# Multi-head cross-attention in direct Bass with five hand-synchronised engine programs: split-float32r scores, centred keys, and a per-batch software pipeline

A Trainium2 kernel in raw Bass, reviewed for correctness before it was run.

## The reference

~~~python
import numpy as np
import jax
import jax.numpy as jnp
def _softmax(x, axis=-1):
    return jax.nn.softmax(x, axis=axis)
def _gelu(x):
    return jax.nn.gelu(x, approximate=True)
def _silu(x):
    return jax.nn.silu(x)
def _sigmoid(x):
    return jax.nn.sigmoid(x)
def _layernorm(x, axis=-1, eps=1e-05):
    m = jnp.mean(x, axis=axis, keepdims=True)
    v = jnp.var(x, axis=axis, keepdims=True)
    return (x - m) / jnp.sqrt(v + eps)
def _scatter_add(tgt, idx, src, axis=0):
    return tgt.at[idx].add(src)
def _segment_sum(src, seg, n):
    return jax.ops.segment_sum(src, seg, n)
kernel_name = 'mk_xattn_seq_d1_seqx_r8_1af5b7'
def setup_inputs(seed: int=0):
    np.random.seed(seed)
    _w = jnp.asarray
    def _rec_inputs():
        import jax
        import jax.numpy as jnp
        _rk = jax.random.key(seed)
        x = -0.0002928 + 1 * jax.random.normal(jax.random.fold_in(_rk, 1), (16, 100, 128), jnp.float32)
        _lenS = 100 - jax.random.randint(jax.random.fold_in(_rk, 7), (16,), 0, max(1, 100 // 4) + 1, jnp.int32)
        _lenS2 = 1444 - jax.random.randint(jax.random.fold_in(_rk, 8), (16,), 0, max(1, 1444 // 4) + 1, jnp.int32)
        _ctx_1024P = jax.random.normal(jax.random.fold_in(_rk, 11), (16, 16, 128), jnp.float32)
        _ctx_1024c = jax.random.dirichlet(jax.random.fold_in(_rk, 511), 0.3 * jnp.ones((16,), jnp.float32), (16, 1444))
        _ctx_1024t = jnp.einsum('bsk,bkd->bsd', _ctx_1024c, _ctx_1024P)
        _ctx_1024t = _ctx_1024t * jax.lax.rsqrt(jnp.mean(jnp.square(_ctx_1024t)) + 1e-12) * 0.953939
        ctx_1024 = -1.39393e-06 + 0.999914 * (_ctx_1024t + 0.3 * jax.random.normal(jax.random.fold_in(_rk, 611), (16, 1444, 128), jnp.float32))
        return (x, ctx_1024)
    x, ctx_1024 = _rec_inputs()
    def _L0_xattn_setup():
        import jax, jax.numpy as jnp
        import numpy as np
        NUM_HEADS = 16
        NEG = jnp.float32(-2 ** 32 + 1)
        key = jax.random.key(seed)
        ks = jax.random.split(key, 6)
        B, S, D = (2, 256, 128)
        init = (2.0 / (D + D)) ** 0.5
        return {'queries': jax.random.normal(ks[0], (B, S, D), jnp.float32), 'keys': jax.random.normal(ks[1], (B, S, D), jnp.float32), 'values': jax.random.normal(ks[2], (B, S, D), jnp.float32), 'Wq': jax.random.normal(ks[3], (D, D), jnp.float32) * init, 'bq': jnp.zeros((D,), jnp.float32), 'Wk': jax.random.normal(ks[4], (D, D), jnp.float32) * init, 'bk': jnp.zeros((D,), jnp.float32), 'Wv': jax.random.normal(ks[5], (D, D), jnp.float32) * init, 'bv': jnp.zeros((D,), jnp.float32)}
    _L0_xattn_all = _L0_xattn_setup()
    _L0_xattn_in = {k: v for k, v in _L0_xattn_all.items() if k in ('Wq', 'bq', 'Wk', 'bk', 'Wv', 'bv')}
    del _L0_xattn_all
    return {'x': x, 'ctx_1024': ctx_1024, 'L0_xattn_Wq': _L0_xattn_in['Wq'], 'L0_xattn_bq': _L0_xattn_in['bq'], 'L0_xattn_Wk': _L0_xattn_in['Wk'], 'L0_xattn_bk': _L0_xattn_in['bk'], 'L0_xattn_Wv': _L0_xattn_in['Wv'], 'L0_xattn_bv': _L0_xattn_in['bv']}
def reference(x, ctx_1024, L0_xattn_Wq, L0_xattn_bq, L0_xattn_Wk, L0_xattn_bk, L0_xattn_Wv, L0_xattn_bv):
    import jax
    import jax.numpy as jnp
    def _L0_xattn_ref(queries, keys, values, Wq, bq, Wk, bk, Wv, bv):
        import jax, jax.numpy as jnp
        import numpy as np
        NUM_HEADS = 16
        NEG = jnp.float32(-2 ** 32 + 1)
        H = NUM_HEADS
        B, Sq, D = queries.shape
        Sk = keys.shape[1]
        dh = D // H
        Q = jax.nn.relu(queries @ Wq + bq)
        K = jax.nn.relu(keys @ Wk + bk)
        V = jax.nn.relu(values @ Wv + bv)
        Qh = Q.reshape(B, Sq, H, dh).transpose(2, 0, 1, 3)
        Kh = K.reshape(B, Sk, H, dh).transpose(2, 0, 1, 3)
        Vh = V.reshape(B, Sk, H, dh).transpose(2, 0, 1, 3)
        scale = jnp.float32(1.0 / dh ** 0.5)
        scores = jnp.einsum('hbqd,hbkd->hbqk', Qh, Kh) * scale
        key_mask = jnp.sign(jnp.abs(jnp.sum(jax.lax.stop_gradient(keys), axis=-1)))
        scores = jnp.where(key_mask[None, :, None, :] == 0.0, NEG, scores)
        attn = jax.nn.softmax(scores, axis=-1)
        q_mask = jnp.sign(jnp.abs(jnp.sum(jax.lax.stop_gradient(queries), axis=-1)))
        attn = attn * q_mask[None, :, :, None]
        out = jnp.einsum('hbqk,hbkd->hbqd', attn, Vh)
        out = out.transpose(1, 2, 0, 3).reshape(B, Sq, D)
        return out + queries
    x = _L0_xattn_ref(x, ctx_1024, ctx_1024, L0_xattn_Wq, L0_xattn_bq, L0_xattn_Wk, L0_xattn_bk, L0_xattn_Wv, L0_xattn_bv)
    return x
_drawn_inputs = setup_inputs
def setup_inputs(seed=0):
    import zlib
    import numpy as np
    out = dict(_drawn_inputs(seed))
    spreads = {'L0_xattn_bq': (0.0, 0.8), 'L0_xattn_bk': (0.0, 2.0), 'L0_xattn_bv': (0.0, 0.1)}
    factors = {}
    for name, (base, spread) in spreads.items():
        noise = np.random.default_rng([zlib.crc32(name.encode()), seed]).standard_normal(out[name].shape)
        drawn = base * np.exp(spread * noise) if base else spread * noise
        out[name] = jnp.asarray(drawn.astype(out[name].dtype))
    for name, factor in factors.items():
        out[name] = (out[name] * factor).astype(out[name].dtype)
    return out
~~~

## The kernel

A first version; none has passed the check yet.

The kernel computes sixteen-head cross-attention for sixteen batches, overlapping key loading, projection, scores, exponentials, value products and output normalisation across batches. Keys are centred by their per-feature maximum, so the ReLU'd queries give non-positive scores and a fixed exponent shift replaces a row maximum. Queries and keys are split into float32r high and low parts, replicated over four partition slots, so one 128-deep matmul sums all four partial products. A keep column beside the values supplies the softmax denominator and removes padded keys.

~~~python
from contextlib import ExitStack
import concourse.bass as bass
from concourse import mybir
F32 = mybir.dt.float32
F32R = mybir.dt.float32r
I32 = mybir.dt.int32
ALU = mybir.AluOpType
ACT = mybir.ActivationFunctionType
AX = mybir.AxisListType
P = 128
BANK = 512
SLOTS = 4
HEADS = 16
QUAD = 4
PAIR = 2
VCOLS = 32
SCORE_SLOTS = 3
PROB_SLOTS = 4
LEAD = 2
SHIFT = 40.0
BOUND_LIMIT = 100.0
NEG = float(2 ** 32)
def attention(
    nc: bass.Bass,
    x: bass.AP,
    xT: bass.AP,
    ctxT: bass.AP,
    Wq: bass.AP,
    bq: bass.AP,
    Wk: bass.AP,
    bk: bass.AP,
    Wv: bass.AP,
    bv: bass.AP,
    out: bass.AP,
):
    B, SQ, D = x.shape
    SK = ctxT.shape[2]
    DH = D // HEADS
    SCALE = 1.0 / DH ** 0.5
    KT = -(-SK // P)
    SKP = KT * P
    QUADS = HEADS // QUAD
    PAIRS = HEADS // PAIR
    HALVES = 2
    HALF_PAIRS = PAIRS // HALVES
    HALF_QUADS = QUADS // HALVES
    UNITS = KT * HALVES
    QCOLS = QUAD * SQ
    PCOLS = PAIR * SQ
    VW = D + 1
    VGROUP = 3
    VGROUPS = KT // VGROUP
    KCHUNKS = SKP // BANK
    QB = 4
    assert D == P and DH * QUAD == 32 and VGROUP * VW <= BANK and HALF_PAIRS * VCOLS == P
    assert UNITS % SCORE_SLOTS == 0 and UNITS % PROB_SLOTS == 0 and B % 2 == 0 and B % QB == 0
    assert QB * SQ <= BANK and QCOLS <= BANK and HALVES * PCOLS <= BANK
    REPLICAS = SLOTS * QUADS
    ctx = ExitStack()
    with ctx:
        def sb(name, shape, dt=F32):
            return ctx.enter_context(nc.sbuf_tensor(name, shape, dt))
        def sem(name):
            return ctx.enter_context(nc.semaphore(name))
        wq_sb = sb("wq_sb", [P, D])
        wk_sb = sb("wk_sb", [P, D])
        wv_sb = sb("wv_sb", [P, VW])
        bq_sb = sb("bq_sb", [P, 1])
        bk_sb = sb("bk_sb", [P, 1])
        bv_sb = sb("bv_sb", [P, D])
        ident = sb("ident", [P, P])
        blockmask = sb("blockmask", [P, QUAD])
        shift_sb = sb("shift_sb", [P, 1])
        keyT = sb("keyT", [P, 2, SKP])
        queryT = sb("queryT", [P, B * SQ])
        query_rep = sb("query_rep", [P, QUADS, B * SQ], F32R)
        query_bd = sb("query_bd", [P, 2, QUADS, QCOLS], F32R)
        k_raw = sb("k_raw", [P, SKP])
        k_cent = sb("k_cent", [P, SKP])
        k_high = sb("k_high", [P, SKP], F32R)
        k_low = sb("k_low", [P, SKP], F32R)
        k_parts = sb("k_parts", [P, 2, QUADS, SKP], F32R)
        k_chunk_max = sb("k_chunk_max", [P, KCHUNKS + 1])
        k_max = sb("k_max", [P, 2])
        v_biased = sb("v_biased", [P, 2, VGROUP, D])
        keep = sb("keep", [P, KT])
        values = sb("values", [P, 2, KT, PAIRS, VCOLS])
        probs = sb("probs", [P, PROB_SLOTS, HALF_QUADS, QCOLS])
        o_sb = sb("o_sb", [P, HALVES * PCOLS])
        inv_den = sb("inv_den", [SQ, HALVES * PAIR, HALF_PAIRS])
        o_norm = sb("o_norm", [SQ, D])
        x_sb = sb("x_sb", [SQ, B, D])
        q_sum = sb("q_sum", [SQ, B])
        q_mask = sb("q_mask", [SQ, B])
        out_sb = sb("out_sb", [SQ, B, D])
        q_max = sb("q_max", [P, B])
        xT_sb = probs[:].rearrange("p a b c -> p (a b c)")[:, 0:B * SQ]
        q_high = probs[:].rearrange("p a b c -> p (a b c)")[:, B * SQ:2 * B * SQ]
        q_low = values[:, 1].rearrange("p a b c -> p (a b c)")[:, 0:B * SQ]
        scores_ps = ctx.enter_context(nc.psum_tensor("scores_ps", [P, SCORE_SLOTS, HALF_QUADS, BANK], F32))
        o_ps = ctx.enter_context(nc.psum_tensor("o_ps", [P, BANK], F32))
        work_ps = ctx.enter_context(nc.psum_tensor("work_ps", [P, BANK], F32))
        xT_loaded = sem("xT_loaded")
        wq_loaded = sem("wq_loaded")
        wk_loaded = sem("wk_loaded")
        wv_loaded = sem("wv_loaded")
        x_loaded = sem("x_loaded")
        key_loaded = sem("key_loaded")
        pads_zeroed = sem("pads_zeroed")
        consts_ready = sem("consts_ready")
        values_zeroed = sem("values_zeroed")
        ident_ready = sem("ident_ready")
        mask_step = sem("mask_step")
        q_projected = sem("q_projected")
        q_relued = sem("q_relued")
        q_split = sem("q_split")
        q_replicated = sem("q_replicated")
        q_masked = sem("q_masked")
        work_filled = sem("work_filled")
        work_free = sem("work_free")
        k_max_ready = sem("k_max_ready")
        k_high_ready = sem("k_high_ready")
        k_cent_ready = sem("k_cent_ready")
        k_low_ready = sem("k_low_ready")
        k_replicated = sem("k_replicated")
        qbd_ready = sem("qbd_ready")
        keep_ready = sem("keep_ready")
        v_ready = sem("v_ready")
        scores_ready = sem("scores_ready")
        probs_ready = sem("probs_ready")
        pv_done = sem("pv_done")
        o_copied = sem("o_copied")
        den_inverted = sem("den_inverted")
        o_half_normed = sem("o_half_normed")
        out_ready = sem("out_ready")
        out_stored = sem("out_stored")
        WORKS = KCHUNKS + VGROUPS
        def works_before(b):
            return WORKS if isinstance(b, int) and b == 0 else (WORKS + 1) * b + WORKS - 1
        def pairs_loop(eng, first, last, body):
            with nc.Fori(0, (last - first) // 2, engines=[eng.engine], hint_back_edge=True) as i:
                for k in range(2):
                    body(first + k + 2 * i, (first + k) % 2)
        block = ctx.enter_context(nc.Block())
        @block.sync
        def _(sp):
            def load_keys(b, parity):
                sp.dma_start(keyT[:, parity, 0:SK], ctxT[b] if isinstance(b, int) else
                             ctxT[bass.ds(b, 1)].rearrange("a d k -> (a d) k")).then_inc(key_loaded, 16)
            def replicate(parity, source, slots, done):
                for t in range(QUADS):
                    for s in slots:
                        sp.dma_start(k_parts[32 * s:32 * s + 32, parity, t, :].bitcast(F32),
                                     source[32 * t:32 * t + 32, :].bitcast(F32)).then_inc(done, 16)
            def spread_keys(b, parity):
                sp.wait_ge(k_high_ready, b + 1)
                replicate(parity, k_high, (0, 2), k_replicated)
                sp.wait_ge(k_low_ready, b + 1)
                replicate(parity, k_low, (1, 3), k_replicated)
            def store(b):
                sp.wait_ge(out_ready, b + 1)
                dst = out[b] if isinstance(b, int) else out[bass.ds(b, 1)].rearrange("a q d -> (a q) d")
                src = out_sb[:, b, :] if isinstance(b, int) else \
                    out_sb[:, bass.ds(b, 1), :].rearrange("q a d -> q (a d)")
                sp.dma_start(dst, src).then_inc(out_stored, 16)
            load_keys(0, 0)
            sp.dma_start(wk_sb[:], Wk).then_inc(wk_loaded, 16)
            sp.dma_start(bk_sb[:], bk).then_inc(wk_loaded, 16)
            sp.dma_start(xT_sb.rearrange("p (b q) -> p b q", b=B), xT).then_inc(xT_loaded, 16)
            sp.dma_start(wq_sb[:], Wq).then_inc(wq_loaded, 16)
            sp.dma_start(bq_sb[:], bq).then_inc(wq_loaded, 16)
            sp.dma_start(wv_sb[:, 0:D], Wv).then_inc(wv_loaded, 16)
            sp.dma_start(bv_sb[:], bv.to_broadcast([P, D])).then_inc(wv_loaded, 16)
            load_keys(1, 1)
            sp.dma_start(x_sb[:], x.rearrange("b q d -> q b d")).then_inc(x_loaded, 16)
            spread_keys(0, 0)
            def batch(b, parity, more=True, before=True):
                if more:
                    sp.wait_ge(work_free, works_before(b))
                    load_keys(b + 2, parity)
                if before:
                    sp.wait_ge(scores_ready, UNITS * b)
                spread_keys(b + 1, 1 - parity)
                if before:
                    store(b - 1)
            batch(0, 0, before=False)
            pairs_loop(sp, 1, B - 3, batch)
            batch(B - 3, (B - 3) % 2)
            batch(B - 2, (B - 2) % 2, more=False)
            store(B - 2)
            store(B - 1)
            sp.wait_ge(out_stored, 16 * B)
        @block.gpsimd
        def _(pool):
            nc.gpsimd.memset(keyT[:, :, SK:SKP], 0.0).then_inc(pads_zeroed, 1)
            nc.gpsimd.memset(wv_sb[:, D:VW], 1.0).then_inc(pads_zeroed, 1)
            nc.gpsimd.memset(shift_sb[:], SHIFT).then_inc(consts_ready, 1)
            nc.gpsimd.memset(values[:, 0], 0.0).then_inc(values_zeroed, 1)
            nc.gpsimd.memset(blockmask[:], 1.0).then_inc(mask_step, 1)
            pool.wait_ge(mask_step, 1)
            for s in range(SLOTS):
                part = blockmask[32 * s:32 * s + 32, :]
                nc.gpsimd.affine_select(out=part, in_=part, compare_op=ALU.is_ge, fill=0.0, base=0,
                                        pattern=[[-DH, QUAD]], channel_multiplier=1).then_inc(mask_step, 1)
            pool.wait_ge(mask_step, 1 + SLOTS)
            for s in range(SLOTS):
                part = blockmask[32 * s:32 * s + 32, :]
                nc.gpsimd.affine_select(out=part, in_=part, compare_op=ALU.is_ge, fill=0.0, base=DH - 1,
                                        pattern=[[DH, QUAD]], channel_multiplier=-1).then_inc(mask_step, 1)
            pool.wait_ge(mask_step, 1 + 2 * SLOTS)
            nc.gpsimd.memset(ident[:], 0.0).then_inc(ident_ready, 1)
            pool.wait_ge(ident_ready, 1)
            nc.gpsimd.affine_select(out=ident[:], in_=ident[:], compare_op=ALU.not_equal, fill=1.0, base=0,
                                    pattern=[[-1, P]], channel_multiplier=1).then_inc(ident_ready, 1)
            pool.wait_ge(ident_ready, 2)
            pool.wait_ge(q_replicated, 16 * REPLICAS)
            nc.gpsimd.memset(values[:, 1], 0.0).then_inc(values_zeroed, 1)
        @block.scalar
        def _(act):
            for part, source, slots in ((1, q_high, (0, 1)), (2, q_low, (2, 3))):
                act.wait_ge(q_split, part)
                for t in range(QUADS):
                    for s in slots:
                        act.dma_start(query_rep[32 * s:32 * s + 32, t, :].bitcast(F32),
                                      source[32 * t:32 * t + 32, :]).then_inc(q_replicated, 16)
            act.wait_ge(consts_ready, 1)
            act.wait_ge(q_replicated, 16 * REPLICAS)
            def batch(b, parity):
                for u in range(UNITS):
                    act.wait_ge(scores_ready, UNITS * b + u + 1)
                    if not isinstance(b, int) or b > 0 or u >= PROB_SLOTS:
                        act.wait_ge(pv_done, UNITS * b + u + 1 - PROB_SLOTS)
                    nc.scalar.activation(probs[:, u % PROB_SLOTS], scores_ps[:, u % SCORE_SLOTS, :, 0:QCOLS],
                                         ACT.Exp, bias=shift_sb[:], scale=SCALE).then_inc(probs_ready, 1)
            batch(0, 0)
            pairs_loop(act, 1, B - 1, batch)
            batch(B - 1, 1)
        @block.tensor
        def _(pe):
            def work(index):
                if not isinstance(index, int) or index > 0:
                    pe.wait_ge(work_free, index)
            def project_keys(parity, c):
                return nc.tensor.matmul(work_ps[:], wk_sb[:], keyT[:, parity, c * BANK:(c + 1) * BANK],
                                        start=True, stop=True)
            def project_values(parity, g):
                for n in range(VGROUP):
                    kt = g * VGROUP + n
                    mm = nc.tensor.matmul(work_ps[:, n * VW:(n + 1) * VW], keyT[:, parity, kt * P:(kt + 1) * P],
                                          wv_sb[:], start=True, stop=True)
                return mm
            def transpose_outputs():
                for n in range(HALVES * PAIR):
                    mm = nc.tensor.transpose(work_ps[0:SQ, n * P:(n + 1) * P], o_sb[:, n * SQ:(n + 1) * SQ],
                                             ident[:])
                return mm
            def prepare(b, parity, k, index):
                if k == 0:
                    pe.wait_ge(key_loaded, 16 * (b + 1))
                work(index)
                if k < KCHUNKS:
                    project_keys(parity, k).then_inc(work_filled, 1)
                else:
                    project_values(parity, k - KCHUNKS).then_inc(work_filled, 1)
            def scores(b, parity, u):
                kt, half = divmod(u, HALVES)
                if u == 0:
                    pe.wait_ge(k_replicated, 16 * REPLICAS * (b + 1))
                    pe.wait_ge(qbd_ready, b + 1)
                if not isinstance(b, int) or b > 0 or u >= SCORE_SLOTS:
                    pe.wait_ge(probs_ready, UNITS * b + u + 1 - SCORE_SLOTS)
                for n in range(HALF_QUADS):
                    t = half * HALF_QUADS + n
                    mm = nc.tensor.matmul(scores_ps[:, u % SCORE_SLOTS, n, 0:QCOLS],
                                          k_parts[:, parity, t, kt * P:(kt + 1) * P],
                                          query_bd[:, parity, t, :], start=True, stop=True)
                mm.then_inc(scores_ready, 1)
            def value_products(b, parity, u):
                kt, half = divmod(u, HALVES)
                if u == 0:
                    pe.wait_ge(v_ready, (KT + 1) * (b + 1))
                    if not isinstance(b, int) or b > 0:
                        pe.wait_ge(o_copied, b)
                pe.wait_ge(probs_ready, UNITS * b + u + 1)
                for c in range(HALF_PAIRS):
                    n, off = divmod(c * PCOLS, QCOLS)
                    mm = nc.tensor.matmul(
                        o_ps[c * VCOLS:(c + 1) * VCOLS, half * PCOLS:(half + 1) * PCOLS],
                        values[:, parity, kt, half * HALF_PAIRS + c, :],
                        probs[:, u % PROB_SLOTS, n, off:off + PCOLS],
                        start=(u == 0), stop=(kt == KT - 1), skip_group_check=True)
                mm.then_inc(pv_done, 1)
            OUT_STEP = 4
            PREPARE = {0: 0, 1: 1, 2: 2, 8: 3, 11: 4, 14: 5, 17: 6}
            def batch(b, parity, first=False, last=False):
                used = works_before(b)
                for u in range(UNITS):
                    if u + LEAD < UNITS:
                        scores(b, parity, u + LEAD)
                    elif not last:
                        scores(b + 1, 1 - parity, u + LEAD - UNITS)
                    if not last and u in PREPARE:
                        prepare(b + 1, 1 - parity, PREPARE[u], used)
                        used = used + 1
                    if not first and u == OUT_STEP:
                        work(used)
                        pe.wait_ge(o_copied, b)
                        transpose_outputs().then_inc(work_filled, 1)
                        used = used + 1
                    value_products(b, parity, u)
                return used
            pe.wait_ge(wk_loaded, 32)
            pe.wait_ge(pads_zeroed, 2)
            for k in range(KCHUNKS):
                prepare(0, 0, k, k)
            pe.wait_ge(xT_loaded, 16)
            pe.wait_ge(wq_loaded, 32)
            for g in range(B // QB):
                nc.tensor.matmul(scores_ps[:].rearrange("p a b c -> p (a b) c")[:, g, 0:QB * SQ], wq_sb[:],
                                 xT_sb[:, g * QB * SQ:(g + 1) * QB * SQ], start=True, stop=True
                                 ).then_inc(q_projected, 1)
            pe.wait_ge(wv_loaded, 32)
            for k in range(KCHUNKS, WORKS):
                prepare(0, 0, k, k)
            pe.wait_ge(q_relued, B // QB)
            pe.wait_ge(ident_ready, 2)
            for u in range(LEAD):
                scores(0, 0, u)
            batch(0, 0, first=True)
            pairs_loop(pe, 1, B - 1, batch)
            used = batch(B - 1, 1, last=True)
            work(used)
            pe.wait_ge(o_copied, B)
            transpose_outputs().then_inc(work_filled, 1)
        @block.vector
        def _(dve):
            v = nc.vector
            def center_keys(b, k0, before):
                for c in range(KCHUNKS):
                    dve.wait_ge(work_filled, k0 + c + 1)
                    if c == 0 and before:
                        dve.wait_ge(k_low_ready, b)
                    v.tensor_scalar(k_raw[:, c * BANK:(c + 1) * BANK], work_ps[:], bk_sb[:], None, ALU.add
                                    ).then_inc(work_free, 1)
                dve.wait_ge(work_free, k0 + KCHUNKS)
                v.tensor_reduce(k_chunk_max[:, 0:1], k_raw[:], AX.X, ALU.max).then_inc(k_max_ready, 1)
                dve.wait_ge(k_max_ready, 2 * b + 1)
                v.tensor_scalar(k_max[:, 0:1], k_chunk_max[:, 0:1], 0.0, None, ALU.max).then_inc(k_max_ready, 1)
                dve.wait_ge(k_max_ready, 2 * b + 2)
                if before:
                    dve.wait_ge(k_replicated, 16 * REPLICAS * b)
                v.tensor_scalar(k_high[:], k_raw[:], 0.0, k_max[:, 0:1], ALU.max, ALU.subtract
                                ).then_inc(k_high_ready, 1)
                v.tensor_scalar(k_cent[:], k_raw[:], 0.0, k_max[:, 0:1], ALU.max, ALU.subtract
                                ).then_inc(k_cent_ready, 1)
                dve.wait_ge(k_high_ready, b + 1)
                dve.wait_ge(k_cent_ready, b + 1)
                v.tensor_tensor(k_low[:], k_cent[:], k_high[:].bitcast(F32), ALU.subtract
                                ).then_inc(k_low_ready, 1)
            def finish_values(b, parity, g, index, before):
                rows = slice(g * VGROUP, (g + 1) * VGROUP)
                dve.wait_ge(work_filled, index + 1)
                work = work_ps[:, 0:VGROUP * VW].rearrange("p (n w) -> p n w", w=VW)
                v.tensor_scalar(keep[:, rows], work[:, :, D], 0.0, None, ALU.not_equal).then_inc(keep_ready, 1)
                v.tensor_tensor(v_biased[:, g % 2], work[:, :, 0:D],
                                bv_sb[:].unsqueeze(1).to_broadcast([P, VGROUP, D]), ALU.add
                                ).then_inc(work_free, 1)
                dve.wait_ge(keep_ready, VGROUPS * b + g + 1)
                dve.wait_ge(work_free, index + 1)
                for n in range(VGROUP):
                    kt = g * VGROUP + n
                    v.tensor_scalar(values[:, parity, kt, :, 0:PAIR * DH],
                                    v_biased[:, g % 2, n].rearrange("p (a w) -> p a w", w=PAIR * DH),
                                    0.0, keep[:, kt:kt + 1], ALU.max, ALU.mult).then_inc(v_ready, 1)
            def finish_keep(b, parity):
                v.tensor_copy(values[:, parity, :, :, PAIR * DH],
                              keep[:].unsqueeze(2).to_broadcast([P, KT, PAIRS])).then_inc(v_ready, 1)
            def spread_queries(b, parity):
                src = query_rep[:, :, b * SQ:(b + 1) * SQ] if isinstance(b, int) else \
                    query_rep[:, :, bass.ds(b * SQ, SQ)]
                for t in range(QUADS):
                    ins = v.tensor_tensor(
                        query_bd[:, parity, t, :].rearrange("p (h q) -> p h q", h=QUAD),
                        src[:, t].bitcast(F32).unsqueeze(1).to_broadcast([P, QUAD, SQ]),
                        blockmask[:].unsqueeze(2).to_broadcast([P, QUAD, SQ]), ALU.mult)
                ins.then_inc(qbd_ready, 1)
            def copy_outputs(b):
                dve.wait_ge(pv_done, UNITS * (b + 1))
                v.tensor_copy(o_sb[:], o_ps[:, 0:HALVES * PCOLS]).then_inc(o_copied, 1)
            def finish_outputs(b, index):
                dve.wait_ge(work_filled, index + 1)
                t = work_ps[0:SQ, :].rearrange("q (rj c w) -> q rj c w", c=HALF_PAIRS, w=VCOLS)
                v.reciprocal(inv_den[:], t[:, :, :, PAIR * DH]).then_inc(den_inverted, 1)
                dve.wait_ge(den_inverted, b + 1)
                o = o_norm[:].rearrange("q (r c j d) -> q r c j d", r=HALVES, c=HALF_PAIRS, j=PAIR)
                t = work_ps[0:SQ, :].rearrange("q (r j c w) -> q r j c w", r=HALVES, j=PAIR, w=VCOLS)
                i = inv_den[:].rearrange("q (r j) c -> q r j c", j=PAIR)
                for j, done in ((0, o_half_normed), (1, work_free)):
                    v.tensor_tensor(o[:, :, :, j, :], t[:, :, j, :, j * DH:(j + 1) * DH],
                                    i[:, :, j, :].unsqueeze(3).to_broadcast([SQ, HALVES, HALF_PAIRS, DH]),
                                    ALU.mult).then_inc(done, 1)
                dve.wait_ge(o_half_normed, b + 1)
                dve.wait_ge(work_free, index + 1)
                at = slice(b, b + 1) if isinstance(b, int) else bass.ds(b, 1)
                v.scalar_tensor_tensor(out=out_sb[:, at, :].rearrange("q a d -> q (a d)"), in0=o_norm[:],
                                       scalar=q_mask[:, at], in1=x_sb[:, at, :].rearrange("q a d -> q (a d)"),
                                       op0=ALU.mult, op1=ALU.add).then_inc(out_ready, 1)
            def batch(b, parity, first=False, last=False):
                used = works_before(b)
                if not first:
                    copy_outputs(b - 1)
                if not last:
                    center_keys(b + 1, used, True)
                    used = used + KCHUNKS
                if not first:
                    finish_outputs(b - 1, used)
                    used = used + 1
                if not last:
                    for g in range(VGROUPS):
                        finish_values(b + 1, 1 - parity, g, used, True)
                        used = used + 1
                    finish_keep(b + 1, 1 - parity)
                    spread_queries(b + 1, 1 - parity)
                return used
            dve.wait_ge(wk_loaded, 32)
            center_keys(0, 0, False)
            dve.wait_ge(wq_loaded, 32)
            for g in range(B // QB):
                dve.wait_ge(q_projected, g + 1)
                v.tensor_scalar(queryT[:, g * QB * SQ:(g + 1) * QB * SQ],
                                scores_ps[:].rearrange("p a b c -> p (a b) c")[:, g, 0:QB * SQ],
                                bq_sb[:], 0.0, ALU.add, ALU.max).then_inc(q_relued, 1)
            dve.wait_ge(q_relued, B // QB)
            v.tensor_copy(q_high.bitcast(F32R), queryT[:]).then_inc(q_split, 1)
            dve.wait_ge(q_split, 1)
            v.tensor_tensor(q_low.bitcast(F32R), queryT[:], q_high, ALU.subtract).then_inc(q_split, 1)
            dve.wait_ge(wv_loaded, 32)
            dve.wait_ge(values_zeroed, 1)
            for g in range(VGROUPS):
                finish_values(0, 0, g, KCHUNKS + g, False)
            finish_keep(0, 0)
            dve.wait_ge(mask_step, 1 + 2 * SLOTS)
            dve.wait_ge(q_replicated, 16 * REPLICAS)
            spread_queries(0, 0)
            dve.wait_ge(x_loaded, 16)
            v.tensor_reduce(q_sum[:], x_sb[:], AX.X, ALU.add).then_inc(q_masked, 1)
            dve.wait_ge(q_masked, 1)
            v.tensor_scalar(q_mask[:], q_sum[:], 0.0, None, ALU.not_equal).then_inc(q_masked, 1)
            dve.wait_ge(q_masked, 2)
            dve.wait_ge(values_zeroed, 2)
            batch(0, 0, first=True)
            pairs_loop(dve, 1, B - 1, batch)
            used = batch(B - 1, 1, last=True)
            copy_outputs(B - 1)
            finish_outputs(B - 1, used)
def kernel(**inputs):
    import numpy as np
    import concourse.bacc as bacc
    from concourse.bass_utils import run_bass_kernel_spmd
    a = {name: np.asarray(value) for name, value in inputs.items()}
    arrays = {
        "x": a["x"],
        "xT": np.ascontiguousarray(a["x"].transpose(2, 0, 1)),
        "ctxT": np.ascontiguousarray(a["ctx_1024"].transpose(0, 2, 1)),
        "Wq": a["L0_xattn_Wq"],
        "bq": a["L0_xattn_bq"].reshape(-1, 1),
        "Wk": a["L0_xattn_Wk"],
        "bk": a["L0_xattn_bk"].reshape(-1, 1),
        "Wv": a["L0_xattn_Wv"],
        "bv": a["L0_xattn_bv"].reshape(1, -1),
    }
    nc = bacc.Bacc("TRN2", target_bir_lowering=False, num_devices=1)
    args = [nc.dram_tensor(f"in_{name}", value.shape, mybir.dt.from_np(value.dtype), kind="ExternalInput").ap()
            for name, value in arrays.items()]
    args.append(nc.dram_tensor("out", a["x"].shape, F32, kind="ExternalOutput").ap())
    attention(nc, *args)
    r = run_bass_kernel_spmd(nc, [{f"in_{name}": value for name, value in arrays.items()}], core_ids=[0])
    return r.results[0]["out"]
~~~

## The check

The check is the build for the chip, then a run in the instruction-level simulator with its race detector on. The run must end, and the outputs must be finite and agree with the reference within bounds. The ways it can end:

A. it passes
B. a data race: two accesses to the same memory (SBUF, PSUM or DRAM) that nothing orders, a PSUM bank conflict among them
C. a semaphore race: a wait that different increments can meet, or an increment or clear that is not ordered with a wait and can change what the wait sees
D. deadlock or hang: instructions wait on each other for ever, whether the build finds the cycle, the simulator stops, or the run times out
E. NaN or inf turns up in an output or on the way
F. wrong values: finite, but they differ from the reference by more than the check allows
G. a read of memory that was never written or still holds another tile's data, or an access out of bounds
H. the build refuses the kernel: no space, an operand or instruction that the hardware rules do not allow, or a check of the builder such as low-precision accumulation
I. the chip stops the program with an error

## The review, before the run

**Capacity.** The listed tensors total about 193,000 bytes per partition, which fits. PSUM is six banks for `scores_ps`, one for `o_ps` and one for `work_ps`: exactly eight.

**Work bank.** PE fills and DVE empties `work_ps` under `work_filled`/`work_free`. Batch 0 preparation uses 7 works, batch 0 uses 7 more, and batches 1 to 14 use 8 each, so `works_before(1)=14` and `works_before(2)=22`. Both engines use the order three key chunks, transpose, four value groups. The tail indices 126 and 127 agree.

**Scores and probabilities.** There are 24 units, divisible by 3 score slots and 4 probability slots. PE waits `UNITS * b + u + 1 - SCORE_SLOTS` and ACT waits `UNITS * b + u + 1 - PROB_SLOTS`. Slot reuse is ordered and the waits form no cycle.

**Output bank.** `start=(u == 0)` clears each column quadrant once. The second half's first write finds clear bits and overwrites. `o_copied` guards the next batch's clear.

**Aliases.** `xT_sb` and `q_high` lie in `probs`, and `q_low` lies in `values[:, 1]`. ACT's first exponential and Pool's second memset both wait `q_replicated` at 256, after every reader.

**Replicated keys.** DVE waits `k_replicated` at `16 * REPLICAS * b` before rewriting `k_high`. Increments for a new batch therefore cannot begin until the old total is reached. SP's `scores_ready` wait protects `k_parts`.

**Same-engine DVE hazards.** `k_raw`, `k_max`, `keep`, `v_biased`, `inv_den` and `o_norm` each have a wait between writer and reader. Rewrites follow later waits on the same in-order engine.

**Layout.** The pair, half and quad mapping checks out: head = 2(4r+c)+j, with the denominator at column 16. Padded keys sum to exactly zero, so `keep` removes them. Columns 17–31 of `values` are zeroed for both parities.

**Numerics.** Centred scores are at most zero. A pessimistic best score near -34 still gives about e^6 after the shift of 40, so neither overflow nor a zero denominator is expected.

**Least trusted: `key_loaded`.** One semaphore counts every key load, with up to two loads outstanding. SP issues `load_keys(0, 0)` and later `load_keys(1, 1)` with no wait on the first. PE then does `pe.wait_ge(key_loaded, 16 * (b + 1))`, which is 16 for batch 0. Both loads add to that count, so load 1's increments can help satisfy the wait before load 0 has landed.

The same happens in steady state. `sp.wait_ge(work_free, works_before(b))` proves that batch b's keys were consumed; it says nothing about load b+1. SP may therefore issue load b+2 while PE still waits for 16(b+2), the count meant to prove load b+1 landed. Alternating `keyT` parity protects the buffer but does not make the count unambiguous.

The Trainium skill's "DMA: Bandwidth & Descriptors" says completion is not FIFO per issuing engine, and that two in-flight DMAs sharing a semaphore can satisfy a wait early. It asks for one semaphore per in-flight slot. The other multi-DMA semaphores avoid this: `wk_loaded`, `wq_loaded`, `wv_loaded`, `q_replicated` and `out_stored` wait for the full total, and `k_replicated` is serialised. If ordering on the SP queue were accepted as completion order, this doubt would close, but no line of the kernel establishes it. Two parity semaphores would remove it.

**Other doubts.** The build might object to `k_parts`, a float32r matmul operand filled by DMAs through `.bitcast(F32)`. It might also object to the register-offset pointer scalar `q_mask[:, at]`. `affine_select` on slices at 32s assumes a slice-relative partition index.

Chances: A 30%, B 7%, C 43%, D 2%, E 1%, F 4%, G 1%, H 11%, I 1%.

Forecast: C

## The result

The version passed the check.

## Why

No earlier try and no run with a part left out is shown, so the pass is a fact and the reasons below are read from the code.

**Key loads.** `key_loaded` alone is ambiguous: loads L and L+1 may both be outstanding, and both add to it. Every read of `keyT`, however, also sits behind another full wait.
- SP issues `load_keys(0, 0)`, then `wk` and `bk`. PE runs `pe.wait_ge(wk_loaded, 32)` before batch 0's first `prepare`.
- For L from 1 to 15, SP issues load L before `spread_keys` of batch L-1. PE's `scores(L-1, ..., 0)` runs `pe.wait_ge(k_replicated, 16 * REPLICAS * (b + 1))`, and only then comes `prepare(L, ...)`.

The Trainium skill's "DMA: Bandwidth & Descriptors" says a semaphore increment lands only after every earlier write of its SDMA engine. By its rule for engine counts, the 128-row loads and the 32-row replicas each use all 16 engines. A full later count on the same queue therefore proves the load landed. Issuing load L after that spread would remove this cover.

**Replicas.** DVE waits `k_replicated` at 256·b before it rewrites `k_high`, so replicas of two batches never mix in that count. SP's `sp.wait_ge(scores_ready, UNITS * b)` keeps new replicas out of a `k_parts` half still being read.

**Work bank.** PE and DVE must agree on the order of uses. PE prepares key chunks at u = 0, 1, 2, transposes at `OUT_STEP = 4`, then does value groups at 8, 11, 14 and 17. DVE runs `center_keys`, `finish_outputs`, `finish_values`. With `OUT_STEP = 9`, DVE would take a value group for transposed outputs. The counts would still match and the numbers would be wrong.

**Output bank.** `start=(u == 0)` clears each of the four quadrants once per batch. Half 1's first product finds clear bits and overwrites. With `start=(kt == 0)`, half 1 would clear half 0's bits, and half 0's first key tile would be lost when the second overwrote it.

**Values and queries of the other parity.** In batch b, DVE rewrites `values` and `query_bd` last read in batch b-1. `dve.wait_ge(pv_done, UNITS * (b + 1))` in `copy_outputs(b - 1)` comes first. PE finishes matmuls in program order, so that count covers the scores too. Moving `copy_outputs` behind `finish_values` would deadlock: PE's first `value_products` of batch b waits `o_copied` before PE fills the works that DVE would be waiting for.

**Rings.** Within a batch's counts, ACT waits `pv_done` for a count of u-3 and PE waits `probs_ready` for a count of u-2, which is the completion of the slot's previous use. The 24 units divide by 4 and by 3, so slot numbers carry over from batch to batch. With `LEAD = 2`, PE never asks for a probability whose score it has not issued.

**Numerics.** Key parts sit in slots (0, 2) and (1, 3), query parts in (0, 1) and (2, 3), so the four slots hold the four distinct products. Equal slot patterns would double two of them and drop the cross terms. Centring changes all scores of a query within one head equally, which softmax ignores. Padded keys sum to zero and `keep` removes them.

**Not settled.** The output does not say whether the detector accepted `key_loaded` because of these other waits, or because it treats one queue's DMAs as finishing in order. The margin of the fixed shift and the size of the error are not shown.

## On a chip

The key loads rest on the skill page's account of strongly ordered increments and on all 16 engines taking part; no chip run is shown. The exponential's real error (the ScalarE page measures up to 165 ULP) and float32r rounding on silicon are also open. The VectorE page warns that dense semaphore increments from several engines can deadlock on trn2, and this kernel has many; not run.

## The review in hindsight

The forecast was C and the version passed. The step that went wrong is "no line of the kernel establishes it". The review judged `key_loaded` alone and did not ask what else PE had already waited for when it reads `keyT`.

Two lines it knew answer that: `pe.wait_ge(wk_loaded, 32)` before batch 0, and the `k_replicated` wait in `scores`, which completes DMAs issued after the next key load on the same queue. The review cited the page's rule that completion is not FIFO. It left out the same passage's rule that an increment follows all earlier writes of its engine. That rule makes a full 16-engine count on a later DMA of the same queue a proof for the earlier one.

Its point that two loads can feed one count is correct as a remark on the semaphore, and per-parity semaphores would still be clearer. Its checks of the work bank order, slot rings, output bank, aliases and padding agree with the pass. The build doubts about `.bitcast(F32)` and `q_mask[:, at]` are answered by the pass. The doubt about `affine_select` on slices is not fully answered: an absolute partition index would zero `blockmask` in slots 1 to 3 and leave the product of the high parts, and the check's bounds are not shown.

## What to carry to other kernels

When two DMAs in flight share a semaphore, list every wait the reader has already passed, not only the one named after the buffer. By the DMA page, a full count of a later DMA covers an earlier one only on SDMA engines that both use, and each engine round-robins between queues, so check that one queue carries both in that order and work out the engine count of each. One semaphore per in-flight buffer, as that page advises, removes the need for the argument.
